# A change to a kernel

A Trainium2 kernel in raw Bass. Each change is traced through the code before it is run; then its result is given, and at the end why.

## The inputs

The reference program's inputs, by name, type and shape:

~~~text
x: float32 [64, 128, 128]
ctx_768: float32 [64, 77, 96]
mask_1x1xSxS2_bk0: bool [1, 1, 128, 77]
L0_xattn_ln_gamma: float32 [128]
L0_xattn_ln_beta: float32 [128]
L0_xattn_Wq: float32 [128, 1024]
L0_xattn_Wkv: float32 [96, 2048]
L0_xattn_Wo: float32 [1024, 128]
L0_xattn_bo: float32 [128]
L0_ffn_ln_gamma: float32 [128]
L0_ffn_ln_beta: float32 [128]
L0_ffn_fc1_q: int32 [128, 512]
L0_ffn_fc1_scales: float32 [1, 512]
L0_ffn_fc1_bias: float32 [512]
L0_ffn_fc2_q: int32 [512, 128]
L0_ffn_fc2_scales: float32 [4, 128]
L0_ffn_fc2_bias: float32 [128]
L1_xattn_Wq: float32 [128, 512]
L1_xattn_Wk: float32 [96, 512]
L1_xattn_Wv: float32 [96, 512]
L1_xattn_Wo: float32 [512, 128]
L1_xattn_bo: float32 [128]
L1_ffn_W1: float32 [512, 128]
L1_ffn_b1: float32 [512]
L1_ffn_W2: float32 [128, 512]
L1_ffn_b2: float32 [128]
L2_xattn_Wq: float32 [128, 1024]
L2_xattn_Wk: float32 [96, 1024]
L2_xattn_Wv: float32 [96, 1024]
L2_xattn_Wo: float32 [1024, 128]
L2_xattn_bo: float32 [128]
L2_ffn_gate_W: float32 [128, 8]
L2_ffn_W1: float32 [8, 128, 64]
L2_ffn_b1: float32 [8, 64]
L2_ffn_W2: float32 [8, 64, 128]
L2_ffn_b2: float32 [8, 128]
L2_ffn_Ws1: float32 [128, 64]
L2_ffn_bs1: float32 [64]
L2_ffn_Ws2: float32 [64, 128]
L2_ffn_bs2: float32 [128]
L2_ffn_route_scale: float32 []
L3_xattn_Wq: float32 [128, 128]
L3_xattn_bq: float32 [128]
L3_xattn_Wk: float32 [96, 128]
L3_xattn_bk: float32 [128]
L3_xattn_Wv: float32 [96, 128]
L3_xattn_bv: float32 [128]
L3_ffn_W1: float32 [8, 128, 512]
L3_ffn_b1: float32 [8, 512]
L3_ffn_W2: float32 [8, 512, 128]
L3_ffn_b2: float32 [8, 128]
L3_ffn_Wr: float32 [128, 8]
L3_ffn_br: float32 [8]
L3_ffn_gamma: float32 [128]
L3_ffn_beta: float32 [128]
~~~

## The kernel

This version passes the check below. Parts that the changes do not touch are left out, as marked.

~~~python
from contextlib import ExitStack
import numpy as np
import concourse.bass as bass
import concourse.mybir as mybir
F32 = mybir.dt.float32
F32R = mybir.dt.float32r
BF16 = mybir.dt.bfloat16
ALU = mybir.AluOpType
ACT = mybir.ActivationFunctionType
AX = mybir.AxisListType
ds = bass.ds
P = 128
# ... lines 13 to 17 left out
GROUPS = BATCH // GT
# ... lines 19 to 21 left out
BANK = 512
class Counter:
    def __init__(self, sem, credit=0):
        self.sem, self.credit, self.base = sem, credit, credit
# ... lines 26 to 31 left out
        self.sem, self.base, self.credit, self.total = sem, base, credit, total
    def at(self, n):
        return n + self.base
    def free(self, n):
        return n + 1 + (self.base - self.credit)
def for_groups(eng, body, peel=1):
# ... lines 38 to 42 left out
def three_passes(eng, out, lhs, rhs, start=True, stop=True):
    eng.matmul(out, lhs[0], rhs[0], start=start, stop=False)
    eng.matmul(out, lhs[0], rhs[1], start=False, stop=False)
    return eng.matmul(out, lhs[1], rhs[0], start=False, stop=stop)
def bc(ap, n):
    return ap.unsqueeze(2).broadcast_to([ap.shape[0], ap.shape[1], n])
class Core:
    def __init__(self, nc, ctx, ins, out):
        self.nc, self.ctx, self.ins, self.out = nc, ctx, ins, out
        self.x = self.sb(ctx, "x", [P, BATCH, P], F32)
        self.ident = self.sb(ctx, "ident", [P, P], F32)
# ... lines 54 to 66 left out
        self.ps_o = ctx.enter_context(nc.psum_tensor("ps_o", [P, BANK], F32))
        self.counters = {}
        self.credits = []
    def sb(self, ctx, name, shape, dt):
        return ctx.enter_context(self.nc.sbuf_tensor(name, shape, dt))
    def bank(self, n):
# ... lines 73 to 76 left out
        return self.ps_t[:, n - 5, :] if n < 7 else self.ps_o[:, :]
# ... lines 78 to 85 left out
        for who, sem, credit in self.credits:
# ... lines 87 to 95 left out
class LayerNorm:
    def __init__(self, core, twice=False, bias=None, dest=None, once=False):
        self.dest = dest or (lambda g, k: core.z[:, k, :])
        self.core, self.twice, self.bias = core, twice, bias
# ... lines 100 to 103 left out
        self.pool_steps = 2 if not twice else 8 if once else 7
# ... lines 105 to 108 left out
        self.bias_added = core.claim("bias_added", GROUPS) if bias is not None else None
# ... lines 110 to 118 left out
    def pool(self, eng, g, par=0):
# ... lines 120 to 128 left out
        if self.twice:
# ... lines 130 to 136 left out
    def pool_bias(self, eng, g):
        if self.bias is None:
            return
        c = self.core
        eng.wait_ge(self.z_ready.sem, self.z_ready.at(GT * g + GT))
        xg = c.x[:, ds(GT * g, GT), :]
        eng.tensor_tensor(xg, xg, self.bias[:, :].unsqueeze(1).broadcast_to([P, GT, P]), ALU.add)\
           .then_inc(self.bias_added.sem, 1)
    def vector_z(self, eng, g):
# ... lines 146 to 149 left out
        for k in range(GT):
            xk = c.x[:, ds(GT * g + k, 1), :].rearrange("p a d -> p (a d)")
            eng.tensor_scalar(self.dest(g, k), xk, c.mean_var[:, k, 0:1], c.rstd[:, k:k + 1],
                              ALU.subtract, ALU.mult).then_inc(self.z_ready.sem, 1)
# ... lines 154 to 160 left out
class BatchStats:
# ... lines 162 to 164 left out
        self.core = core
# ... lines 166 to 177 left out
    def vector(self, eng):
        row = lambda t, b: t[:, ds(b, 1), :].rearrange("p a d -> p (a d)")
# ... lines 180 to 183 left out
        for q in range(self.PARTS):
            with eng.Fori(self.TILES // GT * q, self.TILES // GT * (q + 1)) as g:
                for k in range(GT):
                    eng.bn_stats(row(self.stats, GT * g + k), row(self.core.x, GT * g + k))\
# ... lines 188 to 196 left out
    def scalar(self, eng):
        for q in range(self.PARTS):
            part = slice(self.TILES * q, self.TILES * (q + 1))
            eng.wait_ge(self.aggr_ready.sem, self.aggr_ready.at(self.TILES * (q + 1)))
            eng.activation(self.rstd[:, part], self.mv[:, part, 1], ACT.Sqrt, bias=self.core.eps[:, 0:1])\
               .then_inc(self.std_ready.sem, 1)
    def wait(self, eng, part=PARTS - 1):
        eng.wait_ge(self.rstd_ready.sem, self.rstd_ready.at(part + 1))
class SavedLayerNorm(LayerNorm):
    def __init__(self, core, batch, bias=None, dest=None):
        self.core, self.batch, self.bias, self.once = core, batch, bias, False
        self.dest = dest or (lambda g, k: core.z[:, k, :])
        self.z_ready = core.claim("z_ready", GT * GROUPS)
        self.bias_added = core.claim("bias_added", GROUPS) if bias is not None else None
# ... lines 211 to 214 left out
    def vector_z(self, eng, g):
        for k in range(GT):
            b = GT * g + k
            eng.tensor_scalar(self.dest(g, k), self.core.x[:, ds(b, 1), :].rearrange("p a d -> p (a d)"),
                              self.batch.mean_of(b), self.batch.rstd_of(b), ALU.subtract, ALU.mult)\
# ... lines 220 to 231 left out
class Setup(Phase):
# ... lines 233 to 236 left out
        self.core = core
        ctx = core.ctx
        self.scope = ExitStack()
        core.ct_scope = ExitStack()
        ctx.callback(core.ct_scope.close)
        core.ct_hi = core.sb(core.ct_scope, "ct_hi", [CDIM, BATCH * KEYS], F32R)
        core.ct_lo = core.sb(core.ct_scope, "ct_lo", [CDIM, BATCH * KEYS], F32R)
# ... lines 244 to 254 left out
    def sync(self, eng):
        c = self.core
        for q in range(4):
            b = slice(16 * q, 16 * q + 16)
            eng.dma_start(self.rows[:, b, :], c.ins["ctx_768"][b].rearrange("b k c -> k b c"))\
               .then_inc(self.ctx_loaded.sem, 16)
    def load_x(self, eng):
        c = self.core
        for q in range(8):
            b = slice(8 * q, 8 * q + 8)
# ... lines 265 to 268 left out
    def gpsimd(self, eng):
        c = self.core
        eng.memset(c.ident[:, :], 0.0).then_inc(self.const_ready.sem, 1)
        eng.wait_ge(self.const_ready.sem, self.const_ready.at(1))
        eng.affine_select(out=c.ident[:, :], in_=c.ident[:, :], compare_op=ALU.not_equal, fill=1.0,
# ... lines 274 to 276 left out
        eng.tensor_copy(c.ident_bf[:, :], c.ident[:, :]).then_inc(self.const_ready.sem, 1)
# ... lines 278 to 280 left out
    def tensor(self, eng):
        c = self.core
        eng.wait_ge(self.const_ready.sem, self.const_ready.at(3))
        for n in range(self.BANKS):
# ... lines 285 to 287 left out
            for j, b in enumerate(self.cols(n)):
                mm = eng.transpose(c.bank(n % self.RING)[0:CDIM, j * KEYS:(j + 1) * KEYS],
                                   self.rows[:, b, :], c.ident[0:KEYS, 0:KEYS])
            mm.then_inc(self.ctx_turned.sem, 1)
    def scalar(self, eng):
        c = self.core
        for n in range(self.BANKS):
            w = len(self.cols(n)) * KEYS
            s = slice(self.PER * n * KEYS, self.PER * n * KEYS + w)
# ... lines 297 to 299 left out
    def vector(self, eng):
        c = self.core
        for n in range(self.BANKS):
            w = len(self.cols(n)) * KEYS
            s = slice(self.PER * n * KEYS, self.PER * n * KEYS + w)
            eng.wait_ge(self.hi_done.sem, self.hi_done.at(n + 1))
            eng.tensor_tensor(c.ct_lo[:, s], c.bank(n % self.RING)[0:CDIM, 0:w], c.ct_hi[:, s].bitcast(F32),
                              ALU.subtract).then_inc(self.lo_done.sem, 1)
        eng.wait_ge(self.const_ready.sem, self.const_ready.at(5))
        eng.wait_ge(self.lo_done.sem, self.lo_done.at(self.BANKS))
        eng.sem_inc(self.done.sem, 1)
class CrossAttention(Phase):
    WIN = 8
    WINDOWS = BATCH // WIN
    KBLOCK = P // WIN
# ... lines 315 to 320 stand in the diff
        self.setup = setup
        self.src = dict(wq=wq, wk=wk, wv=wv, wo=wo, bo=bo, gamma=gamma, beta=beta, mask=mask)
        self.masked, self.affine = mask is not None, gamma is not None
        H = heads
        self.rows = H * KEYS
        self.chunks = -(-self.rows // P)
        self.full = self.rows // P
        self.uses = -(-self.chunks // GT)
        self.banks = [6, 6, 4] if H == 16 else [4, 4]
        self.NB = len(self.banks)
        self.pairs = H // 2
        self.quads = H // 4
        self.vuses = self.BLOCKS * self.quads
        self.units = self.vuses // 2
        self.rounds = self.units // self.STAGES
        self.key_plan = (7, 7, 2, 0) if H == 16 else (4, 4, 0, 0)
        self.val_plan = (1, 2, 5, 4, 2, 2, 4, 0) if H == 16 else (1, 1, 2, 2, 2, 2, 0, 0)
        self.plan = self.make_plan()
        self.first = self.vuses + H
        self.per_window = 2 * H + self.vuses
        self.gcyc = GT * self.uses + 1
        sb, ctx = core.sb, ExitStack()
        self.scope = ctx
        n = lambda s: f"{name}_{s}"
        self.mt_hi = sb(ctx, n("mt_hi"), [CDIM, H, P], F32R)
        self.mt_lo = sb(ctx, n("mt_lo"), [CDIM, H, P], F32R)
# ... lines 347 to 352 stand in the diff
            self.mask_u8 = sb(ctx, n("mask_u8"), [P, KEYS], mybir.dt.uint8)
            self.mask_add = sb(ctx, n("mask_add"), [P, KEYS], F32)
            self.some_key = sb(ctx, n("some_key"), [P, 2], F32)
        self.zt = sb(ctx, n("zt"), [P, 2, GT * P], F32)
        self.e = sb(ctx, n("e"), [P, 2, self.rows], F32)
        self.pt = sb(ctx, n("pt"), [P, self.chunks, P], F32)
        self.val = sb(ctx, n("val"), [P, 2, self.chunks, P], F32)
        self.mx = sb(ctx, n("mx"), [P, H], F32)
        self.sm = sb(ctx, n("sm"), [P, H], F32)
        self.rs = sb(ctx, n("rs"), [P, H], F32)
        with ExitStack() as prep:
            self.wq = sb(prep, n("wq"), [P, H * HEAD], F32)
            self.wk = sb(prep, n("wk"), [CDIM, H * HEAD], F32)
            self.wv = sb(prep, n("wv"), [CDIM, H * HEAD], F32)
            self.wo = sb(prep, n("wo"), [P, self.pairs, P], F32)
            self.wt = sb(prep, n("wt"), [P, 2, P + 2 * CDIM], F32)
        self.keys = sb(ctx, n("keys"), [P, 2, GT, H, KEYS], F32)
        self.ctw = [sb(ctx, n("window" + h), [CDIM, KEYS * self.WIN], F32R) for h in ("hi", "lo")]
        self.stage = sb(ctx, n("stage"), [P, self.STAGES, self.PART * P], F32)
        ctx.close()
        self.v_dram = core.nc.dram_tensor(n("vals"), (self.WINDOWS, H, KEYS * self.WIN, P), F32,
                                          kind="Internal").ap()
        T = BATCH
# ... lines 376 to 389 stand in the diff
        self.proj_copied = cl("proj_copied", uses)
        tn = GROUPS * self.gcyc
        self.t_done = cl("t_done", tn)
        self.t_copied = cl("t_copied", tn, credit=2, owner="scalar")
        self.stored = [cl(f"vals_stored{s}", 16 * self.rounds * self.WINDOWS) for s in range(self.STAGES)]
        self.val_in = [cl(f"val_in{s}", 32 * T // 2) for s in range(2)]
        self.scores_ready = cl("scores_ready", self.NB * T)
        self.max_ready = cl("max_ready", self.NB * T)
        self.shifted = cl("shifted", self.NB * T)
        self.mask_added = cl("mask_added", self.NB * T) if self.masked else None
        self.exp_ready = cl("exp_ready", T)
        self.norm_steps = 3 if self.masked else 2
        self.norm_step = cl("norm_step", self.norm_steps * T)
        self.probs_ready = cl("probs_ready", T)
        self.sum_done = cl("sum_done", T)
        self.res_done = cl("res_done", T, credit=2, owner="vector")
# ... lines 406 to 450 left out
    def z_use(self, w, par):
        return 1 + 2 * self.gcyc * w + self.gcyc * par + 2 * self.uses
    def sync(self, eng):
        s = self.src
        if not self.setup:
            eng.wait_ge(self.before.sem, self.before.at(1))
        sem = self.w_loaded.sem
        for dst, src in ((self.wq[:, :], s["wq"]), (self.wk[:, :], s["wk"]), (self.wv[:, :], s["wv"]),
                         (self.wo[:, :, :], s["wo"].rearrange("(p r) d -> r p d", r=P))):
            eng.dma_start(dst, src).then_inc(sem, 16)
        with self.core.nc.allow_non_contiguous_dma("single columns"):
            if self.affine:
                eng.dma_start(self.gb[:, 0:1], s["gamma"].unsqueeze(1)).then_inc(sem, 16)
# ... lines 464 to 470 stand in the diff
            self.store_values(eng, 0, u)
        self.load_values(eng, 0)
        self.load_values(eng, 1)
        for t in range(BATCH - 2):
            w, i = t // self.WIN, t % self.WIN
            if w + 1 < self.WINDOWS:
                for kind, v, _ in self.plan[i]:
                    if kind == "v" and v % 2 == 1:
                        self.store_values(eng, w + 1, v // 2)
            self.load_values(eng, t + 2)
    def store_values(self, eng, w, u):
        block, part = u * 2 // self.quads, (u * 2 % self.quads) // 2
        slot, n = u % self.STAGES, self.value_rows(2 * u)
# ... lines 484 to 488 left out
    def load_values(self, eng, t):
# ... lines 490 to 496 left out
        n, sem = P * self.full, self.val_in[t % 2].sem
        eng.dma_start(self.val[:, t % 2, 0:self.full, :],
                      src[0:n].rearrange("(i p) d -> p i d", p=P)).then_inc(sem, 16)
        eng.dma_start(self.val[0:self.rows - n, t % 2, self.full, :], src[n:self.rows]).then_inc(sem, 16)
# ... lines 501 to 522 left out
    def turn_z(self, eng, g, u, slot):
# ... lines 524 to 526 left out
        for k in range(GT):
            mm = eng.transpose(c.ps_t[:, slot, k * P:(k + 1) * P], c.z[:, k, :], c.ident[:, :])
        mm.then_inc(self.t_done.sem, 1)
    def turn_chunks(self, eng, j, src, use, slot):
        c = self.core
        eng.wait_ge(self.t_copied.sem, self.t_copied.free(use))
        for i in range(GT * j, min(GT * j + GT, self.chunks)):
            w = min(P, self.rows - P * i)
            mm = eng.transpose(c.ps_t[0:w, slot, (i % GT) * P:(i % GT + 1) * P],
                               src[:, P * i:P * i + w], c.ident[:, :])
        mm.then_inc(self.t_done.sem, 1)
    def scores(self, eng, t, zt, keys, first=False):
        c = self.core
        for b in range(self.NB):
            h0, nh = self.head_span(b)
            if not first:
                eng.wait_ge(self.shifted.sem, self.shifted.at(self.NB * (t - 1) + b + 1))
            o = c.ps_s[:, b, 0:nh * KEYS]
            eng.matmul(o, zt, keys[:, h0:h0 + nh, :], start=True, stop=True)\
# ... lines 546 to 564 stand in the diff
                eng.wait_ge(self.wt_ready.sem, self.wt_ready.at(p - 1))
            o = c.ps_t[:, p % 2, :]
            eng.transpose(o[:, 0:P], self.wq[:, cols], c.ident[:, :])
            eng.transpose(o[:, P:P + CDIM], self.wk[:, cols], c.ident[0:CDIM, 0:CDIM])
            eng.transpose(o[:, P + CDIM:P + 2 * CDIM], self.wv[:, cols], c.ident[0:CDIM, 0:CDIM])\
               .then_inc(self.w_turned.sem, 1)
        def products(p):
            eng.wait_ge(self.wt_ready.sem, self.wt_ready.at(p + 1))
            if p >= 2:
                eng.wait_ge(self.lo_done.sem, self.lo_done.at(4 * (p - 1)))
            wt = self.wt[:, p % 2, :]
            for s in range(2):
                r = slice(HEAD * s, HEAD * s + HEAD)
                o = self.products_bank(p, s)
                eng.matmul(o[:, 0:P], wt[r, P:P + CDIM], wt[r, 0:P], start=True, stop=True)
                mm = eng.matmul(o[:, P:2 * P], wt[r, P + CDIM:P + 2 * CDIM], self.wo[r, p, :],
                                start=True, stop=True)
            mm.then_inc(self.prod_done.sem, 1)
        turn_weights(0)
        for p in range(self.pairs):
            if p + 1 < self.pairs:
                turn_weights(p + 1)
            products(p)
        eng.wait_ge(self.lo_done.sem, self.lo_done.at(4 * self.pairs))
        eng.wait_ge(self.hi_done.sem, self.hi_done.at(4 * self.pairs))
        for u in range(self.first):
            if u >= 5:
                eng.wait_ge(self.proj_copied.sem, self.proj_copied.at(u - 4))
            if u < self.vuses:
                self.project_values(eng, c.bank(u % 5), 0, u)
            else:
                self.project_keys(eng, c.bank(u % 5), 0, u - self.vuses)
        self.turn_z(eng, 0, 0, 0)
        eng.wait_ge(self.t_copied.sem, self.t_copied.at(1))
        eng.wait_ge(self.proj_copied.sem, self.proj_copied.at(self.first))
        for k in range(2):
            self.scores(eng, k, self.zt[:, 0, k * P:(k + 1) * P], self.keys[:, 0, k], first=k == 0)
        def window(w, last):
            for i in range(self.WIN):
                t, par, k, n2 = self.WIN * w + i, i // GT, i % GT, (i + 2) % GT
                ends = last and par == 1
                par2 = par if n2 == k + 2 else 1 - par
                plan = self.plan_of(i, last)
                eng.wait_ge(self.probs_ready.sem, self.probs_ready.at(t + 1))
                for j in range(self.uses):
                    self.turn_chunks(eng, j, self.e[:, k % 2, :], self.t_use(w, i, j, last),
                                     self.t_slot(i, j, last))
                    for what in plan[j:j + 1]:
# ... lines 613 to 646 left out
    def copy_zt(self, eng, par, u, slot):
        c = self.core
        eng.wait_ge(self.t_done.sem, self.t_done.at(u + 1))
        if self.affine:
            eng.activation(self.zt[:, par, :], c.ps_t[:, slot, :], ACT.Identity,
                           scale=self.gb[:, 0:1], bias=self.gb[:, 1:2]).then_inc(self.t_copied.sem, 1)
# ... lines 653 to 655 left out
    def copy_chunks(self, eng, j, dst, use, slot):
        c = self.core
        i0, i1 = GT * j, min(GT * j + GT, self.chunks)
# ... lines 659 to 718 left out
    def shift(self, eng, t, par):
# ... lines 720 to 722 left out
        for b in range(self.NB):
# ... lines 724 to 728 left out
            if self.masked:
                eng.tensor_tensor(dest, bank, self.mask_add[:, :].unsqueeze(1).broadcast_to([P, nh, KEYS]),
# ... lines 731 to 737 left out
        for b, (h0, nh, src, dest) in enumerate(source):
            eng.wait_ge(self.max_ready.sem, self.max_ready.at(self.NB * t + b + 1))
            eng.tensor_tensor(dest, src, bc(self.mx[:, h0:h0 + nh], KEYS), ALU.subtract)\
# ... lines 741 to 755 left out
    def residual(self, eng, t, k):
# ... lines 757 to 759 left out
        eng.tensor_tensor(xt, c.ps_o[:, (k % 2) * P:(k % 2 + 1) * P], xt, ALU.add)\
           .then_inc(self.res_done.sem, 1)
    def vector(self, eng):
        c = self.core
        eng.wait_ge(self.before.sem, self.before.at(1))
        eng.wait_ge(self.w_loaded.sem, self.w_loaded.at(16 * self.loads))
        if self.masked:
            m = self.mask_ready
            eng.tensor_scalar(self.mask_add[:, :], self.mask_u8[:, :], -1.0, 1e30, ALU.add, ALU.mult)\
               .then_inc(m.sem, 1)
            eng.tensor_reduce(self.some_key[:, 0:1], self.mask_u8[:, :], AX.X, ALU.add).then_inc(m.sem, 1)
            eng.wait_ge(m.sem, m.at(2))
            eng.reciprocal(self.some_key[:, 1:2], self.some_key[:, 0:1]).then_inc(m.sem, 1)
            eng.wait_ge(m.sem, m.at(3))
            eng.tensor_scalar(self.some_key[:, 1:2], self.some_key[:, 1:2], 0.0, 1.0, ALU.mult, ALU.add)\
# ... lines 775 to 780 stand in the diff
            for s, w in [(s, w) for s in range(2) for w in range(2)]:
                eng.wait_ge(self.hi_done.sem, self.hi_done.at(4 * p + 2 * s + 2))
                h, l = ((self.mt_hi, self.mt_lo), (self.vo_hi, self.vo_lo))[w]
                eng.scalar_tensor_tensor(out=l[:, 2 * p + s, :],
                                         in0=self.products_bank(p, s)[:, w * P:(w + 1) * P],
                                         scalar=(HEAD ** -0.5, 1.0)[w],
                                         in1=h[:, 2 * p + s, :].bitcast(F32), op0=ALU.mult,
                                         op1=ALU.subtract).then_inc(self.lo_done.sem, 1)
        if self.setup:
            self.setup.wait_x(eng)
            self.ln.vector_stats(eng, 0)
        self.ln.vector_z(eng, 0)
        self.ln.vector_stats(eng, 1)
        self.shift(eng, 0, 0)
        self.shift(eng, 1, 1)
        self.normalise(eng, 0, 0)
        def body(g, par, left):
            last = left == 0
# ... lines 799 to 806 stand in the diff
                    self.normalise(eng, t + 1, (k + 1) % 2)
                if not (last and k >= 2):
                    self.shift(eng, t + 2, k % 2)
                self.residual(eng, t, k)
                if left > 1 and k == GT - 1:
                    self.ln.vector_stats(eng, g + 2)
        for_groups(eng, body)
        eng.wait_ge(self.res_done.sem, self.res_done.at(BATCH))
# ... lines 815 to 831 stand in the diff
        with eng.Fori(0, self.WINDOWS - 2) as w:
# ... lines 833 to 839 stand in the diff
            eng.tensor_copy(ctw[:, :].rearrange("c (k b) -> c k b", b=self.WIN),
                            ct[:, cols].rearrange("c (b k) -> c k b", b=self.WIN))\
               .then_inc(self.window_ready.sem, 1)
class Hidden(Phase):
    RING = 4
    row_bias = False
    def setup(self, before, widths, func, ln, gated=False):
        core = self.core
        self.before, self.widths, self.func, self.gated = before, widths, func, gated
        self.C = len(widths)
        cl = core.claim
        self.ln = ln
        G, C = GROUPS, self.C
# ... lines 853 to 862 left out
        sb = self.core.sb
# ... lines 864 to 870 left out
    def turn_z(self, eng, g, par):
        c = self.core
        eng.wait_ge(self.ln.z_ready.sem, self.ln.z_ready.at(GT * g + GT))
        for k in range(GT):
            mm = eng.transpose(c.bank(5)[:, k * P:(k + 1) * P], c.z[:, k, :], c.ident[:, :])
        mm.then_inc(self.zt_turned.sem, 1)
    def hidden(self, eng, g, par, first=False):
# ... lines 878 to 890 left out
    def output(self, eng, g, par, tiles=range(GT)):
# ... lines 892 to 928 left out
    def copy_zt(self, eng, g, par, first=False):
# ... lines 930 to 933 left out
        if self.affine is not None:
            ins = eng.activation(self.zt[:, :], src, ACT.Identity, scale=self.affine[:, 0:1],
                                 bias=self.affine[:, 1:2])
# ... lines 937 to 939 left out
    def activate(self, eng, g, par, first=False):
        eng.wait_ge(self.added.sem, self.added.free(g))
        for c in range(self.C):
            w = self.widths[c]
            eng.wait_ge(self.hid_done.sem, self.hid_done.at(self.C * g + c + 1))
            eng.activation(self.hid[0:w, par, c, :], self.hbank(c)[0:w, :], self.func,
                           bias=self.b1[0:w, c:c + 1]).then_inc(self.act_done.sem, 1)
# ... lines 947 to 959 left out
    def split_zt(self, eng, g, par):
# ... lines 961 to 964 left out
        eng.tensor_tensor(lo, self.zt[:, :], hi.bitcast(F32), ALU.subtract).then_inc(self.zt_split.sem, 1)
    def apply_gates(self, eng, g, par, which=range(5)):
        pass
    def add_output(self, eng, g, par):
        c = self.core
        eng.wait_ge(self.out_done.sem, self.out_done.at(g + 1))
        if self.ln.bias_added is not None:
            eng.wait_ge(self.ln.bias_added.sem, self.ln.bias_added.at(g + 1))
# ... lines 973 to 1007 left out
    def gpsimd(self, eng):
# ... lines 1009 to 1011 left out
        self.ln.pool_bias(eng, 0)
        with eng.Fori(1, GROUPS) as g:
            self.ln.pool(eng, g)
            self.ln.pool_bias(eng, g)
class SiluFfn(Hidden):
    F = 512
    row_bias = True
    LOW = 32
    def __init__(self, core, before):
        self.core = core
        self.i = {k[len("L0_ffn_"):]: v for k, v in core.ins.items() if k.startswith("L0_ffn_")}
        C = self.F // P
        sb, ctx = core.sb, ExitStack()
        self.affine = sb(ctx, "f0_gb", [P, 2], F32)
        self.b1 = sb(ctx, "f0_b1", [P, C], F32)
        self.bias = sb(ctx, "f0_b2", [P, P], F32)
# ... lines 1028 to 1032 left out
        self.ones = sb(ctx, "f0_ones", [P, P], F32R)
        self.bias_rows = sb(ctx, "f0_bias_rows", [P, GT, P], F32R)
        self.setup(before, [P] * C, ACT.Silu, LayerNorm(core, True, None, once=True))
# ... lines 1036 to 1038 left out
        self.rows_clear = core.claim("rows_clear", 2)
        self.prep = core.claim("prep_step", 9)
    def sync(self, eng):
        i = self.i
        eng.wait_ge(self.before.sem, self.before.at(1))
        with self.core.nc.allow_non_contiguous_dma("small columns"):
            for dst, src in (
                    (self.q1[:, :], i["fc1_q"]), (self.s1[:, :], i["fc1_scales"][0].partition_broadcast(P)),
                    (self.q2[:, :, :], i["fc2_q"].rearrange("(c p) d -> p c d", p=P)),
                    (self.s2[:, :, :].rearrange("p c d -> p (c d)"),
                     i["fc2_scales"].rearrange("c d -> (c d)").partition_broadcast(P)),
                    (self.affine[:, 0:1], i["ln_gamma"].unsqueeze(1)),
                    (self.affine[:, 1:2], i["ln_beta"].unsqueeze(1)),
                    (self.b1[:, :], i["fc1_bias"].rearrange("(c p) -> p c", p=P))):
                eng.dma_start(dst, src).then_inc(self.loaded.sem, 16)
        eng.wait_ge(self.rows_clear.sem, self.rows_clear.at(1))
        for row in (0, self.LOW):
            eng.dma_start(self.bias[row:row + 1, :], i["fc2_bias"].unsqueeze(0)).then_inc(self.loaded.sem, 16)
    def gpsimd(self, eng):
        eng.wait_ge(self.before.sem, self.before.at(1))
        eng.memset(self.bias[:, :], 0.0).then_inc(self.rows_clear.sem, 1)
        eng.wait_ge(self.rows_clear.sem, self.rows_clear.at(1))
        for_groups(eng, lambda g, par, left: self.ln.pool(eng, g, par))
    def add_bias(self, eng, par):
        eng.matmul(self.obank(par), self.ones[:, :], self.bias_rows[:, :, :].rearrange("p k d -> p (k d)"),
                   start=True, stop=False)
    def vector(self, eng):
# ... lines 1066 to 1075 left out
        eng.tensor_scalar(self.bias[:, :], self.bias[:, :], 0.5, None, ALU.mult).then_inc(p.sem, 1)
# ... lines 1077 to 1079 left out
        eng.tensor_tensor(self.w1[1][:], self.s1[:], self.w1[0][:].bitcast(F32), ALU.subtract)\
           .then_inc(p.sem, 1)
        bias = self.bias[:, :].unsqueeze(1).broadcast_to([P, GT, P])
        low = slice(self.LOW, 2 * self.LOW)
        eng.tensor_copy(self.bias_rows[:, :, :], bias).then_inc(p.sem, 1)
        eng.tensor_scalar(self.ones[:, :], self.core.ident[:, :], 0.0, 1.0, ALU.mult, ALU.add).then_inc(p.sem, 1)
        eng.wait_ge(p.sem, p.at(8))
        eng.tensor_tensor(self.bias_rows[low], bias[low], self.bias_rows[low].bitcast(F32), ALU.subtract)\
# ... lines 1088 to 1097 left out
class QuantFfn(Phase):
    F = 512
    def __init__(self, core, before):
        self.core, self.before = core, before
# ... lines 1102 to 1104 left out
        sb, ctx = core.sb, ExitStack()
# ... lines 1106 to 1110 left out
        self.bias = sb(ctx, n("b2"), [P, P], F32)
# ... lines 1112 to 1123 left out
        cl, G = core.claim, GROUPS
        self.loaded = cl("w_loaded", 16 * 4)
        self.ln = LayerNorm(core, False, self.bias,
# ... lines 1127 to 1144 left out
    def sync(self, eng):
        s, sem = self.src, self.loaded.sem
        eng.wait_ge(self.before.sem, self.before.at(1))
        with self.core.nc.allow_non_contiguous_dma("small columns"):
# ... lines 1149 to 1151 left out
            eng.dma_start(self.bias[:, :], s["b2"].partition_broadcast(P)).then_inc(sem, 16)
    def gpsimd(self, eng):
# ... lines 1154 to 1160 left out
        with eng.Fori(0, GROUPS) as g:
            self.ln.pool(eng, g)
            self.ln.pool_bias(eng, g)
        over_partitions(1)
        over_partitions(2)
    def scales(self, eng, n):
# ... lines 1167 to 1173 left out
        do(eng.tensor_scalar(sc(5), sc(5), MAGIC, MAGIC, ALU.add, ALU.subtract))
# ... lines 1175 to 1180 left out
    def quantise(self, eng, n, src, tmp, dst, claim, g):
# ... lines 1182 to 1186 left out
        eng.tensor_scalar(dst, tmp, MAGIC, None, ALU.subtract).then_inc(claim.sem, 1)
# ... lines 1188 to 1194 left out
    def vector(self, eng):
# ... lines 1196 to 1210 left out
        eng.tensor_scalar(self.wq[:], self.w[:], MAGIC, None, ALU.subtract).then_inc(self.wq_ready.sem, 1)
# ... lines 1212 to 1306 left out
    def scalar(self, eng):
# ... lines 1308 to 1319 left out
        def gelu(n, par):
            for k in range(C):
                eng.wait_ge(self.hid_done.sem, self.hid_done.at(C * n + k + 1))
                eng.activation(self.h[:, par, k, :], c.bank(k), ACT.Gelu, scale=self.sc[:, 0, 4:5],
                               bias=self.b1[:, k:k + 1]).then_inc(self.act_done.sem, 1)
# ... lines 1325 to 1343 left out
class TopTwo:
    def __init__(self, core, ctx, name, chain, parts=P, tiles=BATCH):
        sb, self.shape = core.sb, [parts, tiles, 8]
# ... lines 1347 to 1358 left out
    def vector(self, eng, score):
        do = lambda ins: self.chain.step(eng, ins)
        rank = self.rank[:, :].unsqueeze(1).broadcast_to(self.shape)
# ... lines 1362 to 1372 left out
class GatedFfn(Hidden):
# ... lines 1374 to 1376 left out
    def __init__(self, core, before):
        self.core = core
        i = {k[len("L2_ffn_"):]: v for k, v in core.ins.items() if k.startswith("L2_ffn_")}
        self.i = i
        sb, ctx = core.sb, ExitStack()
# ... lines 1382 to 1385 left out
        self.bias = sb(ctx, n("bs2"), [P, P], F32)
# ... lines 1387 to 1401 left out
        self.setup(before, [P] * 4 + [self.H], ACT.Gelu, gated=True,
                   ln=SavedLayerNorm(core, self.batch, self.bias))
        self.buffers(ctx, n(""))
        ctx.close()
        cl, G = core.claim, GROUPS
# ... lines 1407 to 1420 left out
    def sync(self, eng):
        i, sem = self.i, self.loaded.sem
        eng.wait_ge(self.before.sem, self.before.at(1))
        ld = lambda dst, src: eng.dma_start(dst, src).then_inc(sem, 16)
        with self.core.nc.allow_non_contiguous_dma("small columns"):
# ... lines 1426 to 1433 left out
            ld(self.b1[0:self.H, 4:5], i["bs1"].unsqueeze(1))
            ld(self.bias[:, :], i["bs2"].partition_broadcast(P))
            ld(self.b2[:, :], i["b2"])
            ld(self.gw[:, :], i["gate_W"])
            ld(self.rs[:, :], i["route_scale"].partition_broadcast(P))
    def gpsimd(self, eng):
# ... lines 1440 to 1442 left out
        with eng.Fori(0, GROUPS) as g:
            self.ln.pool_bias(eng, g)
# ... lines 1445 to 1449 left out
    def tensor(self, eng):
# ... lines 1451 to 1453 left out
        def turn(g, par):
            eng.wait_ge(self.ln0.z_ready.sem, self.ln0.z_ready.at(GT * g + GT))
            eng.wait_ge(self.zs_copied.sem, self.zs_copied.free(g))
            for k in range(GT):
                mm = eng.transpose(c.ps_t[:, par, k * P:(k + 1) * P],
                                   self.hid[:, par, 0, k * P:(k + 1) * P], c.ident[:, :])
            mm.then_inc(self.zs_turned.sem, 1)
        turn(0, 0)
        def step(g, par, left):
# ... lines 1463 to 1465 left out
            for k in range(GT):
                mm = eng.matmul(c.ps_o[:, ds(self.E * GT * g + self.E * k, self.E)],
# ... lines 1468 to 1474 left out
    def turn_gates(self, eng, g, par, which):
        c = self.core
        eng.wait_ge(self.gate_staged.sem, self.gate_staged.at(g + 1))
        for j in which:
            eng.wait_ge(self.gate_taken.sem, self.gate_taken.free(5 * g + j))
            o = c.bank(3 + (5 * par + j) % 2)
            for k in range(GT):
                if j < 4:
                    mm = eng.transpose(o[:, k * P:(k + 1) * P],
                                       self.gate_g[:, par, k, 2 * j:2 * j + 2, :].rearrange("p e h -> p (e h)"),
                                       c.ident[:, :])
                else:
                    mm = eng.transpose(o[0:self.E, k * P:(k + 1) * P], self.gate_g[:, par, k, :, 0],
                                       c.ident[:, :])
# ... lines 1489 to 1493 left out
    def scalar(self, eng):
# ... lines 1495 to 1503 left out
        eng.activation(self.score[:, :, :].rearrange("p b e -> p (b e)"), c.ps_o[:, :], ACT.Exp, scale=-1.0)\
# ... lines 1505 to 1509 left out
    def apply_gates(self, eng, g, par, which=range(5)):
# ... lines 1511 to 1521 left out
    def vector(self, eng):
# ... lines 1523 to 1534 left out
        do(eng.tensor_tensor(lo[:], self.w1f[:], hi[:].bitcast(F32), ALU.subtract))
# ... lines 1536 to 1554 left out
class WideAttention(Phase):
    def __init__(self, core, before):
        self.core, self.before = core, before
        i = {k[len("L3_xattn_"):]: v for k, v in core.ins.items() if k.startswith("L3_xattn_")}
        self.i = i
        sb, ctx = core.sb, ExitStack()
# ... lines 1561 to 1568 left out
        self.bias = sb(ctx, n("bv"), [P, P], F32)
# ... lines 1570 to 1578 left out
        cl, G = core.claim, GROUPS
        self.loaded = cl("w_loaded", 16 * 6)
        self.ln = LayerNorm(core, False, self.bias)
# ... lines 1582 to 1596 left out
    def sync(self, eng):
        i, sem = self.i, self.loaded.sem
        eng.wait_ge(self.before.sem, self.before.at(1))
        with self.core.nc.allow_non_contiguous_dma("small columns"):
            for dst, src in ((self.wq, i["Wq"]), (self.wk, i["Wk"]), (self.wv, i["Wv"]),
                             (self.bq, i["bq"].unsqueeze(1)), (self.bk, i["bk"].unsqueeze(1)),
                             (self.bias, i["bv"].partition_broadcast(P))):
                eng.dma_start(dst[:, :], src).then_inc(sem, 16)
    def gpsimd(self, eng):
        eng.wait_ge(self.before.sem, self.before.at(1))
        eng.wait_ge(self.loaded.sem, self.loaded.at(16 * 6))
        with eng.Fori(0, GROUPS) as g:
            self.ln.pool(eng, g)
            self.ln.pool_bias(eng, g)
    def tensor(self, eng):
# ... lines 1612 to 1614 left out
        def prepare(g, par, first=False):
# ... lines 1616 to 1619 left out
            for k in range(GT):
                mm = eng.transpose(c.bank(0)[:, k * P:(k + 1) * P], c.z[:, k, :], c.ident[:, :])
# ... lines 1622 to 1629 left out
            for k in range(GT):
                mm = eng.transpose(c.bank(5)[0:KEYS, k * P:(k + 1) * P],
                                   self.vt[:, par, k * KEYS:(k + 1) * KEYS], c.ident[:, :])
# ... lines 1633 to 1643 left out
        def step(g, par, left):
# ... lines 1645 to 1647 left out
            for k in range(GT):
                mm = eng.transpose(c.bank(6)[0:KEYS, k * P:(k + 1) * P],
                                   self.e[:, par, k * KEYS:(k + 1) * KEYS], c.ident[:, :])
# ... lines 1651 to 1661 left out
    def scalar(self, eng):
# ... lines 1663 to 1665 left out
        def prepare(g, par):
            for n in range(5):
                eng.wait_ge(self.made.sem, self.made.at(5 * g + n + 1))
                dst, src, bias = ((self.zt[:, par], c.bank(0), None),
# ... lines 1670 to 1673 left out
                if bias is None:
                    ins = eng.activation(dst, src, ACT.Copy)
                else:
                    ins = eng.activation(dst, src, ACT.Identity, bias=bias[:, 0:1])
# ... lines 1678 to 1692 left out
    def softmax_front(self, eng, g, par):
# ... lines 1694 to 1698 left out
        eng.tensor_tensor(self.e[:, par].rearrange("p (k s) -> p k s", k=GT), s,
                          bc(self.stat[:, 0, :], KEYS), ALU.subtract).then_inc(self.shifted.sem, 1)
# ... lines 1701 to 1708 left out
    def vector(self, eng):
# ... lines 1710 to 1714 left out
        for f, (hi, lo) in ((self.wk, self.wkp), (self.wv, self.wvp)):
            do(eng.tensor_copy(hi[:, :], f[:, :]))
            do(eng.tensor_tensor(lo[:, :], f[:, :], hi[:, :].bitcast(F32), ALU.subtract))
# ... lines 1718 to 1723 left out
        def step(g, par, left):
# ... lines 1725 to 1731 left out
            eng.wait_ge(self.ln.bias_added.sem, self.ln.bias_added.at(g + 1))
# ... lines 1733 to 1739 left out
class RoutedFfn(Phase):
# ... lines 1741 to 1745 left out
    def __init__(self, core, before):
        self.core, self.before = core, before
        self.i = {k[len("L3_ffn_"):]: v for k, v in core.ins.items() if k.startswith("L3_ffn_")}
        core.ct_scope.close()
        sb, ctx, E, F = core.sb, ExitStack(), self.E, self.F
# ... lines 1751 to 1760 left out
        self.ones = sb(ctx, n("ones"), [P, P], F32)
# ... lines 1762 to 1784 left out
        cl, G, NU = core.claim, GROUPS, 2 * BATCH
# ... lines 1786 to 1821 left out
    def sync(self, eng):
        self.load(eng)
        c = self.core
        for q in range(8):
            eng.wait_ge(self.y_pool.sem, self.y_pool.at(3 * (2 * q + 2)))
            b = slice(8 * q, 8 * q + 8)
            eng.dma_start(c.out[b].rearrange("b t d -> t b d"), c.x[:, b, :]).then_inc(self.stored.sem, 16)
        eng.wait_ge(self.stored.sem, self.stored.at(16 * 8))
    def load(self, eng):
        i, sem = self.i, self.loaded.sem
# ... lines 1832 to 1836 left out
        ld(self.br[:, :], i["br"].partition_broadcast(P))
        ld(self.gamma[:, :], i["gamma"].partition_broadcast(P))
        ld(self.beta[:, :], i["beta"].partition_broadcast(P))
        eng.dma_start(self.b1[:, :], i["b1"].rearrange("e f -> (e f)").partition_broadcast(P))\
# ... lines 1841 to 1843 left out
    def gpsimd(self, eng):
# ... lines 1845 to 1847 left out
        def finish(g, par):
# ... lines 1849 to 1855 left out
            row = lambda a: a[:, :].unsqueeze(1).broadcast_to([P, GT, P])
            eng.wait_ge(self.y_normed.sem, self.y_normed.at(GT * g + GT))
            eng.tensor_tensor(y, y, row(self.gamma), ALU.mult).then_inc(self.y_pool.sem, 1)
            eng.wait_ge(self.y_pool.sem, self.y_pool.at(3 * g + 1))
            eng.tensor_tensor(y, y, row(self.beta), ALU.add).then_inc(self.y_pool.sem, 1)
# ... lines 1861 to 1867 left out
    def tensor(self, eng):
        c, C, F, U, A = self.core, self.C, self.F, self.U, self.AHEAD
        eng.wait_ge(self.before.sem, self.before.at(1))
        def turn_z(g, par):
            eng.wait_ge(self.zb_ready.sem, self.zb_ready.at(GT * g + GT))
            eng.wait_ge(self.y_ready.sem, self.y_ready.free(g))
            for k in range(GT):
                mm = eng.transpose(c.bank(6 + par)[:, k * P:(k + 1) * P], self.z[:, par, k, :], c.ident[:, :])
# ... lines 1876 to 1881 left out
        eng.matmul(c.bank(3)[:, 0:BATCH], self.ones[:, :], self.mr[:, :], start=True, stop=True)\
# ... lines 1883 to 1888 left out
        one = c.ident[0:BATCH, 0:BATCH]
# ... lines 1890 to 1901 left out
        def turn(u, j):
            eng.wait_ge(self.act_done.sem, self.act_done.at(u + 1))
            for k in range(C):
                mm = eng.transpose(c.bank(2 + j % 2)[:, k * P:(k + 1) * P],
                                   self.h[:, j % 4, k * P:(k + 1) * P], c.ident[:, :])
# ... lines 1907 to 1983 left out
    def vector(self, eng):
# ... lines 1985 to 1987 left out
        do(eng.memset(self.ones[:, :], 1.0))
# ... lines 1989 to 1992 left out
        do(eng.tensor_tensor(self.w1[1][:, :], self.wf[:, :], self.w1[0][:, :].bitcast(F32), ALU.subtract))
        def make_z(g, par, tiles=range(GT)):
            for k in tiles:
                col = ds(GT * g + k, 1)
                eng.tensor_scalar(self.z[:, par, k, :], c.x[:, col, :].rearrange("p a d -> p (a d)"),
                                  self.batch.mean_of(GT * g + k), self.batch.rstd_of(GT * g + k), ALU.subtract, ALU.mult)\
# ... lines 1999 to 2005 left out
        def split_low(g, par):
            eng.wait_ge(self.zt_hi_done.sem, self.zt_hi_done.at(g + 1))
            eng.tensor_tensor(self.ztp[1][:, par], self.zt[:, :], self.ztp[0][:, par].bitcast(F32),
                              ALU.subtract).then_inc(self.zt_split.sem, 1)
# ... lines 2010 to 2014 left out
        eng.scalar_tensor_tensor(out=self.zmean[:, :], in0=c.bank(3)[:, 0:BATCH], scalar=-1.0 / P,
                                 in1=self.zmean[:, :], op0=ALU.mult, op1=ALU.add)\
# ... lines 2017 to 2022 left out
        do(eng.tensor_scalar(sc, sc, red, None, ALU.subtract))
# ... lines 2024 to 2033 left out
        do(eng.tensor_tensor(w1, best[:, 1:2], best[:, 0:1], ALU.subtract))
# ... lines 2035 to 2072 left out
        def y_norm(g, par, tiles):
            eng.wait_ge(self.y_rstd.sem, self.y_rstd.at(2 * g + 2))
            for k in tiles:
                y = self.y[:, par, k, :]
                eng.tensor_scalar(y, y, self.mv[:, k, 0:1], self.yr[:, par, k:k + 1], ALU.subtract, ALU.mult)\
# ... lines 2078 to 2118 left out
        core = Core(nc, ctx, ins, out)
# ... lines 2120 to 2144 left out
def build_phases(core):
# ... lines 2146 to 2153 left out
    add(CrossAttention, "a0", 16, i["L0_xattn_Wq"], wkv[:, 0:1024], wkv[:, 1024:2048],
        i["L0_xattn_Wo"], i["L0_xattn_bo"], twice=True,
# ... lines 2156 to 2158 left out
    for name, heads in (("L1", 8), ("L2", 16)):
        add(CrossAttention, "a" + name[1], heads, *(i[f"{name}_xattn_{w}"] for w in ("Wq", "Wk", "Wv", "Wo", "bo")))
# ... lines 2161 to 2196 left out
~~~

## The check

Each version is built for the chip and then run in the instruction-level simulator with its race detector on. The run must end, and the outputs must be finite and agree with the reference within bounds. A version can fail by a data race, a semaphore race, a deadlock, NaN or inf, wrong values, a read of memory that it has not written, or a refusal by the build. The simulator fills memory that was never written with NaN and refuses most reads of bytes that still belong to an earlier tile.

## Change 1, to the kernel above

~~~diff
--- before.py
+++ after.py
@@ -315,6 +315,7 @@
     BLOCKS = -(-KEYS // KBLOCK)
     STAGES = 5
     PART = 8
+    LOW = 32
     def __init__(self, core, name, heads, wq, wk, wv, wo, bo, before, twice=False,
                  gamma=None, beta=None, mask=None, setup=None):
         self.core, self.name, self.heads, self.before = core, name, heads, before
@@ -347,6 +348,8 @@
         self.vo_hi = sb(ctx, n("vo_hi"), [CDIM, H, P], F32R)
         self.vo_lo = sb(ctx, n("vo_lo"), [CDIM, H, P], F32R)
         self.bias = sb(ctx, n("bias"), [P, P], F32)
+        self.ones = sb(ctx, n("ones"), [P, P], F32R)
+        self.bias_rows = sb(ctx, n("bias_rows"), [P, P], F32R)
         if self.affine:
             self.gb = sb(ctx, n("gamma_beta"), [P, 2], F32)
         if self.masked:
@@ -376,14 +379,16 @@
         cl = core.claim
         self.loads = 4 + 2 * self.affine + self.masked
         self.w_loaded = cl("w_loaded", 16 * self.loads)
-        self.bias_loaded = cl("bias_loaded", 16)
+        self.bias_clear = cl("rows_clear", 1)
+        self.bias_loaded = cl("bias_loaded", 32)
+        self.bias_ready = cl("bias_ready", 3)
         self.w_turned = cl("turned", self.pairs)
         self.wt_ready = cl("wt_ready", self.pairs)
         self.prod_done = cl("prod_done", self.pairs)
         self.hi_done = cl("split_hi", 4 * self.pairs)
         self.lo_done = cl("split_lo", 4 * self.pairs)
         self.mask_ready = cl("mask_ready", 5) if self.masked else None
-        self.ln = LayerNorm(core, twice, self.bias)
+        self.ln = LayerNorm(core, twice)
         uses = self.first + (self.WINDOWS - 1) * self.per_window + H
         self.window_ready = cl("window_ready", 2 * self.WINDOWS)
         self.proj_done = cl("proj_done", uses)
@@ -464,7 +469,9 @@
                 eng.dma_start(self.gb[:, 1:2], s["beta"].unsqueeze(1)).then_inc(sem, 16)
             if self.masked:
                 eng.dma_start(self.mask_u8[:, :], s["mask"]).then_inc(sem, 16)
-            eng.dma_start(self.bias[:, :], s["bo"].partition_broadcast(P)).then_inc(self.bias_loaded.sem, 16)
+        eng.wait_ge(self.bias_clear.sem, self.bias_clear.at(1))
+        for row in (0, self.LOW):
+            eng.dma_start(self.bias[row:row + 1, :], s["bo"].unsqueeze(0)).then_inc(self.bias_loaded.sem, 16)
         if self.setup:
             self.setup.load_x(eng)
         for u in range(self.units):
@@ -546,19 +553,22 @@
                .then_inc(self.scores_ready.sem, 1)
     def weighted_sum(self, eng, w, i, last):
         c, t = self.core, self.WIN * w + i
+        eng.wait_ge(self.res_done.sem, self.res_done.at(t))
+        eng.matmul(c.ps_o[:, (i % 2) * P:(i % 2 + 1) * P], self.ones[:, :], self.bias_rows[:, :],
+                   start=True, stop=False)
         eng.wait_ge(self.val_in[i % 2].sem, self.val_in[i % 2].at(32 * (self.WIN // 2 * w + i // 2 + 1)))
-        eng.wait_ge(self.res_done.sem, self.res_done.at(t))
         for n in range(self.chunks):
             r = min(P, self.rows - P * n)
             if n % GT == 0:
                 eng.wait_ge(self.t_copied.sem, self.t_copied.at(self.t_use(w, i, n // GT, last) + 1))
             mm = eng.matmul(c.ps_o[:, (i % 2) * P:(i % 2 + 1) * P], self.pt[0:r, n, :],
-                            self.val[0:r, i % 2, n, :], start=(n == 0), stop=(n == self.chunks - 1))
+                            self.val[0:r, i % 2, n, :], start=False, stop=(n == self.chunks - 1))
         mm.then_inc(self.sum_done.sem, 1)
     def tensor(self, eng):
         c, H = self.core, self.heads
         eng.wait_ge(self.before.sem, self.before.at(1))
         eng.wait_ge(self.w_loaded.sem, self.w_loaded.at(16 * self.loads))
+        eng.wait_ge(self.bias_ready.sem, self.bias_ready.at(3))
         def turn_weights(p):
             cols = slice(P * p, P * p + P)
             if p >= 2:
@@ -775,6 +785,13 @@
                .then_inc(m.sem, 1)
             eng.wait_ge(m.sem, m.at(4))
             eng.sem_inc(m.sem, 1)
+        eng.wait_ge(self.bias_loaded.sem, self.bias_loaded.at(32))
+        eng.tensor_scalar(self.ones[:, :], c.ident[:, :], 0.0, 1.0, ALU.mult, ALU.add).then_inc(self.bias_ready.sem, 1)
+        eng.tensor_copy(self.bias_rows[:, :], self.bias[:, :]).then_inc(self.bias_ready.sem, 1)
+        eng.wait_ge(self.bias_ready.sem, self.bias_ready.at(2))
+        low = slice(self.LOW, 2 * self.LOW)
+        eng.tensor_tensor(self.bias_rows[low], self.bias[low], self.bias_rows[low].bitcast(F32), ALU.subtract)\
+           .then_inc(self.bias_ready.sem, 1)
         if not self.setup:
             self.ln.vector_stats(eng, 0)
         for p in range(self.pairs):
@@ -799,8 +816,6 @@
             for k in range(GT):
                 t = GT * g + k
                 more = not (last and k == GT - 1)
-                if k == 0:
-                    eng.wait_ge(self.ln.bias_added.sem, self.ln.bias_added.at(g + 1))
                 if not last and k == 1:
                     self.ln.vector_z(eng, g + 1)
                 if more:
@@ -815,17 +830,15 @@
         eng.sem_inc(self.done.sem, 1)
     def gpsimd(self, eng):
         eng.wait_ge(self.before.sem, self.before.at(1))
+        eng.memset(self.bias[:, :], 0.0).then_inc(self.bias_clear.sem, 1)
         self.copy_window(eng, 0)
         self.ln.pool(eng, 0)
-        eng.wait_ge(self.bias_loaded.sem, self.bias_loaded.at(16))
-        self.ln.pool_bias(eng, 0)
         eng.wait_ge(self.proj_done.sem, self.proj_done.at(self.vuses))
         self.copy_window(eng, 1)
         v_last = max(place for mine in self.plan for kind, _, place in mine if kind == "v")
         def groups(w, more):
             for g in (2 * w + 1, 2 * w + 2):
                 self.ln.pool(eng, g)
-                self.ln.pool_bias(eng, g)
             if more:
                 eng.wait_ge(self.proj_done.sem, self.proj_done.at(self.use(w, v_last) + 1))
                 self.copy_window(eng, w + 2)
@@ -833,7 +846,6 @@
             groups(w, True)
         groups(self.WINDOWS - 2, False)
         self.ln.pool(eng, GROUPS - 1)
-        self.ln.pool_bias(eng, GROUPS - 1)
     def copy_window(self, eng, w):
         c, cols = self.core, ds(KEYS * self.WIN * w, KEYS * self.WIN)
         for ctw, ct in zip(self.ctw, (c.ct_hi, c.ct_lo)):
~~~

### Trace

**Step 1. The diff, in order.**
- Adds `LOW = 32`.
- Adds `ones` and `bias_rows`, both [128,128] F32R, before the mask and score buffers.
- Claims: `bias_clear` on the name `"rows_clear"` with total 1; `bias_loaded` 16 becomes 32; new `bias_ready` 3; `LayerNorm(core, twice)` loses its bias and so its `bias_added` claim.
- `sync`: the broadcast load becomes a wait on `bias_clear` and two one-row DMAs to partitions 0 and 32.
- `weighted_sum`: `res_done` wait moved up, a bias matmul with `start=True` added, value matmuls all `start=False`.
- `tensor`: waits `bias_ready.at(3)`.
- `vector`: builds `ones`, `bias_rows` and its low part; drops the `bias_added` wait.
- `gpsimd`: memsets `bias`; drops the `bias_loaded` wait and every `pool_bias`.

**Step 2. Space.** Each new tensor takes 128 × 4 = 512 bytes per partition, 1024 together. The buffers in lines 54 to 66 and the Setup allocations in lines 244 to 254 are left out, so no total can be formed. Whether the shift of the prep weights meets `Setup.rows` rests on those lines too, and nothing printed shows a failure.

**Step 3. Is the bias sum right?** The memset zeroes all 128 rows. Rows 0 and 32 then receive `bo`. `tensor_copy` gives `bias_rows` the rounded value in both rows. For `low` = 32..63, the subtraction leaves the remainder in row 32 and zero in 33..63. `ones` is `ident * 0 + 1`, all ones. The product over 128 partitions is high + remainder = `bo` in every output row. The values are correct.

**Step 4. Order inside the preparation.** The memset increments on completion, and the DMAs are issued after that wait. Two DMAs share a semaphore, but the reader waits for the full 32, which the Trainium skill's DMA page requires for landed data. The low subtraction waits `bias_ready.at(2)`, so the copy has completed. It overwrites partitions that only the copy wrote. PE waits for 3. All operands of the subtraction start at partition 32, in SBUF. Every byte has a writer before its reader.

**Step 5. PSUM group.** The question is whether the new `start=True` clears a live sum.
- t=0: `res_done.at(0)`, bias matmul into columns 0..127, ten chunks for H=16 with `start=False`, the last with `stop=True`.
- t=1: `res_done.at(1)` means residual 0 has read the bank; the bias matmul clears the bits of the whole bank and writes columns 128..255. Tile 0 was already consumed.
- t=63: `res_done.at(63)` holds likewise.

By the Trainium skill's PSUM page the first matmul sets the bits of its columns, and later ones without the flag add. Bias output is [128,128], the same region as each chunk. The `res_done` wait now stands in front of the first write to `ps_o`, so DVE is not reading that bank. F32R and F32 passes both write fp32. This closes.

**Step 6. Removed waits.** `pool_bias` carried a wait on `z_ready` at 4g+4, and the vector body carried `bias_added.at(g + 1)`. Does the residual now overwrite `x` while it is still read? The residual of tile t needs `sum_done`, hence scores, hence `z_ready` of its group, hence that group's statistics. For Pool running ahead into shared `rstd`, the vector queue is printed: `vector_z(0)` before `vector_stats(1)`; later `vector_z(g+1)` at k=1 before `vector_stats(g+2)` at k=3. Pool's own waits are in lines 120 to 136, left out, and the verdict does not rest on them.

**Step 7. Layer 0 start-up.** Sync now stops at `bias_clear.at(1)` before `load_x`. Gpsimd gives it after `before.at(1)`. Setup's vector `done` waits on `const_ready` and `lo_done`, not on x, and the context DMAs belong to Setup's own sync. No cycle is visible here.

**Step 8. The reused name.** Claims with the same name are made by several phases (`"w_loaded"`, `"z_ready"`), and `at(n)` returns `n + self.base`. So a later claim's base counts on earlier claims giving exactly their totals. Who else claims `"rows_clear"`? `SiluFfn` does: `self.rows_clear = core.claim("rows_clear", 2)`. Its printed `gpsimd` is whole and increments once: `eng.memset(self.bias[:, :], 0.0).then_inc(self.rows_clear.sem, 1)`. Its whole `sync` only waits `at(1)`. `tensor` and `scalar` are left out; its base class `Hidden` has no such counter among its printed lines. Parts of `SiluFfn.vector` are left out, but the printed lines there increment `prep_step`.

Running the numbers:

| phase | base | waits for | value after its increments |
|---|---|---|---|
| a0 | 0 | 1 | 1 |
| SiluFfn | 1 | 2 | 2 |
| a1 | 1+2 = 3 | 4 | 3 |

Before this change no printed phase after `SiluFfn` claimed the name, so an over-claimed total of 2 did no harm. Now a1's sync waits for 4 with the semaphore at 3.

**Step 9. Does anything release it?** a1's gpsimd memset is its only increment. Sync never issues the bias rows; vector waits `bias_loaded.at(32)`; PE waits `bias_ready.at(3)`. a1 never finishes, so a2, the next incrementer, never passes its `before`. This is a hang. It would not occur if a left-out line of `SiluFfn.vector` gave the second increment.

**Step 10. Other counts.** `bias_loaded` gives 2 × 16 = 32 against 32; `bias_ready` gives 3 against 3; the attention's own `rows_clear` gives 1 against 1. With `bias_added` neither claimed nor incremented here, later phases' bases stay consistent.

**Step 11. Weighing.** Arithmetic, PSUM grouping and preparation order close. Space and Setup aliasing stay open but without evidence. The fault met first on the printed lines is the `"rows_clear"` base: 4 wanted, 3 given, on every schedule, in the first attention after `SiluFfn`. The forecast is a deadlock, with doubt left by the unseen lines of `SiluFfn.vector` and `claim`.

Verdict before the run: it deadlocks (chance of passing: 35 in 100).

### Result

The version deadlocked.

~~~text
DeadlockException: Deadlock detected!
simulate(): machine quiescent with 57 timeline(s) still parked — deadlock:
  core 0 I-12083: parked on SemWait { wait: SyncWait { sync_type: semaphore, id: 110, ant_name: Some("bias_ready"), wait_mode: sem_ge_imm, wait_value: Some(6), wait_reg: None }, receive_overhead_ns: 29 }
  core 0 I-1555: parked on SemWait { wait: SyncWait { sync_type: semaphore, id: 116, ant_name: Some("aggr_ready"), wait_mode: sem_ge_imm, wait_value: Some(132), wait_reg: None }
~~~

## Trying a fix

Step 8 found this: the over-claim in `SiluFfn` strands `rows_clear` at 3 of 4 in `a1`. There `bias_ready` has base 3, so `at(3)` is the parked 6; the `aggr_ready` wait for 132 likely follows from the stalled vector queue. The claim must equal its single increment.

~~~diff
--- before.py
+++ after.py
@@ -1049,5 +1049,5 @@
         ctx.close()
         self.loaded = core.claim("w_loaded", 16 * 9)
-        self.rows_clear = core.claim("rows_clear", 2)
+        self.rows_clear = core.claim("rows_clear", 1)
         self.prep = core.claim("prep_step", 9)
     def sync(self, eng):
~~~

With a total of 1 in `SiluFfn`, `a1` gets base 2, its memset raises the semaphore to 3, and its sync waits for 3; a further attention gets base 3 and waits for 4. No space or semaphore is added. The risks are an unseen second increment in `SiluFfn.vector`, which the deadlock speaks against, and a race in the later attentions, which the first run never finished. A pass is the likelier outcome. Chance of passing: 84 in 100.

The patched version passed the check.

The pass confirms that the surplus in `SiluFfn`'s claim stranded the later attention, and it fits a single increment there. The patch cures the fault, adds no wait and gives up nothing of the change. Renaming the attention's own claim would be another place to mend, but would leave the surplus standing. The run does not test the claim alone on other orders of phases, and the patched version was not run on a chip.

## Why change 1 failed

`at` returns `n + self.base`. The body of `claim` is left out, but if it sums the earlier totals into the base, as the runs bear out, a later claim of a name counts correctly only if earlier claimants increment it by exactly the totals they claimed: too few can strand its waits, and too many can let them pass early. Before the change `SiluFfn` was the only printed claimant of `"rows_clear"`, so its surplus of 1 met nobody. On a chip the same wait for 4 could never be met, so it would hang too (not run).

The trace in hindsight. Step 8 decided it by computing base 3, a wait for 4 and a value of 3; step 9 followed that to PE's wait on `bias_ready.at(3)`. The deadlock settles the doubt in steps 8 and 9 about left-out lines of `SiluFfn.vector`: a second increment there would have released a1. The patched version leaves the buffers, the matmul group and the removed waits alone, and it passed, so the doubts of steps 2 and 6 produced no fault in the simulator. "ten chunks for H=16" in step 5 rests on `KEYS`, whose value is left out; nothing depended on it.

To carry over. When a change claims a semaphore name that another phase already uses, compare every earlier claim's total with the increments that phase really makes, then compute the next claimant's base and its first wait.
